# A change to a kernel

A Trainium2 kernel in raw Bass. Each change is traced through the code before it is run; then its result is given, and at the end why.

## The inputs

From the reference program:

~~~python
kernel_name = 'mk_hybrid_d1_jaxref_r8_7645d6'
~~~

The reference program's inputs, by name, type and shape:

~~~text
L0_attn_a_x: float32 [8, 256, 128]
L0_attn_a_Wq: float32 [128, 128]
L0_attn_a_Wk: float32 [128, 128]
L0_attn_a_Wv: float32 [128, 128]
L0_attn_a_Wo: float32 [128, 128]
L0_attn_b_qkv_w: float32 [384, 128]
L0_attn_b_qkv_b: float32 [384]
L0_attn_b_proj_w: float32 [128, 128]
L0_attn_b_proj_b: float32 [128]
L0_ffn_router_w: float32 [64, 128]
L0_ffn_e_bias: float32 [64]
L0_ffn_Wg: float32 [64, 128, 64]
L0_ffn_Wu: float32 [64, 128, 64]
L0_ffn_Wd: float32 [64, 64, 128]
L0_ffn_SWg: float32 [128, 128]
L0_ffn_SWu: float32 [128, 128]
L0_ffn_SWd: float32 [128, 128]
~~~

## The kernel

This version passes the check below. Parts that the changes do not touch are left out, as marked.

~~~python
from contextlib import ExitStack
import concourse.bass as bass
from concourse import mybir
F32 = mybir.dt.float32
F32R = mybir.dt.float32r
ALU = mybir.AluOpType
ACT = mybir.ActivationFunctionType
AX_X = mybir.AxisListType.X
P = 128
B, N = 8, 256
T = B * N
TILES = T // P
H, HD = 16, 8
E, I = 64, 64
PAIRS = E // 2
GROUPS = 4
GT = T // GROUPS
GTILES = GT // P
LT = 2 * GTILES
UNITS = H // 2
CHUNKS = H // 4
MT = N // P
UC = 2 * MT * N
VW = 32
VH = HD + 1
VB = H * VH + VW - VH + 1
# ... lines 27 to 29 left out
BIG = float(2 ** 100)
FF_TOK = 512
FF_STEPS = T // FF_TOK
FF_PAIR = 2 * FF_TOK
# ... lines 34 to 39 stand in the diff
ROUTE_PAD = 7680
C_ID, C_HS, C_ROT, C_COS, C_SIN, C_END = 0, 128, 144, 272, 784, 1296
class Steps:
    def __init__(self, eng, sem):
# ... lines 44 to 49 left out
class RouteTiles:
    def __init__(self, sb, f):
        def tile(name, *shape):
            return sb(f"{name}_{f}", [P, *shape])
        self.sc = [tile(f"sc{g}", LT, E) for g in range(2)]
        self.sfc = tile("sfc", LT, E)
# ... lines 56 to 63 left out
        self.mk = tile("mk", LT, E)
        self.k8 = tile("k8", LT, 8)
        self.mr = tile("mr", LT, E)
        self.wsel = tile("wsel", LT, E)
        self.wsum = tile("wsum", LT)
        self.wrec = tile("wrec", LT)
        self.coef = tile("coef", LT, E)
def hybrid(nc, x, consts, wA, wB, bqk, brow, rwT, wexp, out):
# ... lines 72 to 74 left out
    c_d = nc.dram_tensor("routing_coefficients", [E, T], F32, kind="Internal").ap()
    o_d = nc.dram_tensor("heads_by_row", [CHUNKS - 1, 4, VH, T], F32, kind="Internal").ap()
    with ctx:
# ... lines 78 to 84 left out
        eb_s = keep("eb_s", [P, E])
        rw_s = keep("rw_s", [P, E])
# ... lines 87 to 93 left out
        sel = keep("sel", [P, 4, CHUNKS, 32], F32R)
# ... lines 95 to 98 left out
        vt = keep("vt", [P, TILES, VB])
        ps = ctx.enter_context(nc.psum_tensor("ps", [P, 8 * 512], F32))
        def bank(n, k=1):
            return ps[:, 512 * n:512 * (n + k)]
        with ExitStack() as att:
            def sb(name, shape, dt=F32):
                return att.enter_context(nc.sbuf_tensor(name, shape, dt))
            qt = sb("qt", [P, CHUNKS, T], F32R)
            kt = sb("kt", [P, CHUNKS, T], F32R)
            with ExitStack() as att_a:
                def sa(name, shape, dt=F32):
                    return att_a.enter_context(nc.sbuf_tensor(name, shape, dt))
                gk = sa("gk", [P, CHUNKS, T], F32R)
# ... lines 112 to 139 left out
                osb = sa("osb", [P, CHUNKS, N])
                rden = sa("rden", [P, MT, H])
                otok = sa("otok", [P, MT, P])
                oT = sa("oT", [P, N])
        with ExitStack() as late:
# ... lines 145 to 154 left out
            with ExitStack() as att_b:
# ... lines 156 to 176 left out
                o_all = sb_("o_all", [P, CHUNKS, T])
                wr = sb_("wr", [P, CHUNKS, 2 * UC])
# ... lines 179 to 182 left out
            with ExitStack() as ffn:
# ... lines 184 to 194 left out
                with ExitStack() as rtr:
# ... lines 196 to 203 left out
                    f_xT = [sr(f"f_xT{g}", [P, GT]) for g in range(GROUPS)]
# ... lines 205 to 212 left out
                route = [route_0, RouteTiles(sb, 1)]
# ... lines 214 to 262 left out
        s_oTs = sem("oT_ready")
        s_wo = sem("projection_in_psum")
        s_ores = sem("attention_added")
# ... lines 266 to 276 left out
        s_mx = sem("b_max_read")
# ... lines 278 to 282 left out
        s_q2 = sem("b_shifted_q_ready")
        s_s2 = sem("b_shifted_in_psum")
        s_e = sem("b_weights_ready")
        s_bpv = sem("b_pv_in_psum")
        s_bev = sem("b_pv_copied")
# ... lines 288 to 295 left out
        s_fxnT = sem("f_xnT_in_psum")
        s_fxT = sem("f_xT_ready")
# ... lines 298 to 300 left out
        s_lg = sem("logits_in_psum")
        s_sc = sem("scores_ready")
# ... lines 303 to 327 left out
        def lap(f, i, g):
            return GROUPS * f + 2 * i + g + 1
        def group(i, g, width=GT):
            return bass.ds(i * (2 * width) + g * width, width)
        def tok(s, m=0, n=N):
            return slice(s * N + m, s * N + m + n)
        def side(g):
            return 3 * (g % 2)
        def score_bank(h):
# ... lines 337 to 342 stand in the diff
        def gtok(g):
            return slice(g * GT, (g + 1) * GT)
        @block.sync
        def _(sp):
# ... lines 347 to 357 left out
            sp.dma_start(eb_s[:, :], brow[0:1, 2 * P:2 * P + E].broadcast_to([P, E])).then_inc(s_in, 16)
# ... lines 359 to 377 left out
            def store_coefs(f, i):
                for g in range(2):
                    sp.wait_ge(s_ch, lap(f, i, g) + CR_GRP)
# ... lines 381 to 419 left out
            for c in range(CHUNKS - 1):
                sp.wait_ge(s_bev, 4 * (c + 1))
                for j in range(4):
                    sp.dma_start(o_d[c, j, :, :], o_all[32 * j:32 * j + VH, c, :]).then_inc(s_ost, 16)
# ... lines 424 to 429 left out
            sp.wait_ge(s_q2, 2 * B)
# ... lines 431 to 434 left out
            sp.wait_ge(s_oTs, B + CHUNKS)
# ... lines 436 to 445 left out
        def _(pe):
# ... lines 447 to 578 left out
            def pv(v, s, c, w, out, keys=range(MT)):
                for mt in keys:
                    for j in range(4):
                        h = 4 * c + j
                        col = (j * MT + mt) * N
                        last = mm(out[rows(j), :],
                                  v[:, MT * s + mt, h * VH:h * VH + VW], w[:, col:col + N],
                                  start=(mt == 0), stop=(mt == MT - 1), tile_position=(0, 32 * j))
                return last
# ... lines 588 to 603 left out
            def o_token_major(s, half=None):
                pe.wait_ge(s_ev, s + 1 if half != 1 else s + 2)
                if s >= 1 and half != 1:
                    pe.wait_ge(s_ores, s)
# ... lines 608 to 617 left out
            def o_projected(s):
                pe.wait_ge(s_oTs, s + 1)
# ... lines 620 to 622 left out
            def samples_a():
                diff(0)
                recip(0)
                for s in range(B):
                    for u in range(UNITS):
# ... lines 628 to 634 left out
                        if 2 <= s:
                            if u == 1:
                                o_token_major(s - 2)
                            elif u == 3:
                                o_transposed(s - 2)
                            elif u == 5:
# ... lines 641 to 644 left out
                pv_a(B - 2, CHUNKS - 1, 1)
                pe.wait_ge(s_X, B * UNITS)
                f_transposed(0, 0, 0)
                o_token_major(B - 2)
                f_transposed(0, 0, 1)
                pe.wait_ge(s_in, 16 * 4)
                logits(0, 0, 0)
                o_transposed(B - 2)
                logits(0, 0, 1)
# ... lines 654 to 660 left out
                f_transposed(0, 1, 0)
                o_transposed(B - 1)
                o_projected(B - 1)
                logits(0, 1, 0)
                pe.wait_ge(s_ores, B)
                f_transposed(0, 1, 1)
                logits(0, 1, 1)
            def rope_tables():
                pe.wait_ge(s_perm, 1)
                pe.wait_ge(s_xh, lap(0, 1, 0))
# ... lines 671 to 711 left out
            def prepare_b():
                keep_busy(0, 14)
# ... lines 714 to 717 left out
                for g in range(GROUPS):
                    if g + 1 < GROUPS:
                        project_b(g + 1)
                    else:
# ... lines 722 to 724 left out
                        keep_busy(2, 8)
# ... lines 726 to 728 left out
                    else:
                        keep_busy(2, 3)
# ... lines 731 to 734 left out
            def keep_busy(n, k):
                for _ in range(k):
                    mm(bank(n), sel[:, S_QH].rearrange("p c r -> p (c r)"), sel[:, :].rearrange("p s c r -> p (s c r)"))
            def b_score_step(U, nt, i):
                s, c, j0 = unit_b(U)
                return mm(bank(score_bank(2 * U + i))[:, nt * N:(nt + 1) * N], b_qt[rows(j0 + i), c, tok(s, nt * P, P)],
                          b_kt[rows(j0 + i), c, tok(s)], tile_position=(32 * (j0 + i), 0))
            def b_shifted_step(U, mt, i):
# ... lines 743 to 749 stand in the diff
                    pe.wait_ge(s_outL, 4 * GROUPS + 2)
                    pe.wait_ge(s_outR, 3 * GROUPS + 2)
                elif V == 4:
                    pe.wait_ge(s_outL, 4 * GROUPS + 4)
                    pe.wait_ge(s_outR, 3 * GROUPS + 4)
                elif V == UNITS:
                    pe.wait_ge(s_outL, 6 * GROUPS)
                    pe.wait_ge(s_outR, 5 * GROUPS)
                if shifted and U % (UNITS // 2) == 0:
                    pe.wait_ge(s_q2, U // (UNITS // 2) + 1)
                if shifted and U >= 2:
                    pe.wait_ge(s_e, 2 * U - 2)
                if 0 <= U < 12:
# ... lines 763 to 768 stand in the diff
                    if shifted and i == 1 and U >= 1:
                        pe.wait_ge(s_e, 2 * U - 1)
                    for half in range(MT):
                        if scores:
# ... lines 773 to 778 left out
                                last.then_inc(s_s2, 1)
            def b_max_transposed(s):
                pe.wait_ge(s_ms, s + 1)
                if s == 0:
# ... lines 783 to 792 stand in the diff
            def b_max_selected(s, half):
                if half == 0:
                    pe.wait_ge(s_mr, s + 1)
                else:
                    pe.wait_ge(s_q2, 2 * s + 1)
                for c in range(2):
                    last = mm(bank(7)[:, c * N:(c + 1) * N], mxs[:, 2 * half + c, :], mxT[:, :])
                last.then_inc(s_mq, 1)
            def b_max_step(V):
                s, at = (V - UNITS) // UNITS, (V - UNITS) % UNITS
                if V >= UNITS and at == 0:
                    b_max_transposed(s)
                elif V >= UNITS and at in (1, 2):
                    b_max_selected(s, at - 1)
            def pv_b(C, half):
# ... lines 808 to 815 stand in the diff
                for V in range(2, AHEAD):
                    b_tiles(-1, V)
                    b_max_step(V)
                    if V >= AHEAD - 3:
                        keep_busy(3, 6)
                for U in range(B * UNITS + 3):
                    V = U + AHEAD
# ... lines 823 to 831 left out
            def token_major(half, n):
                for r in range(8):
                    last = pe.transpose(bank(n + r // 4)[:, r % 4 * P:(r % 4 + 1) * P],
                                        o_all[:, 3, :].rearrange("p (l r) -> p r l", r=16)[:, 8 * half + r, :], ident)
# ... lines 836 to 839 left out
                last.then_inc(s_oT, 1)
            def projected(c, n):
                pe.wait_ge(s_oTs, B + c + 1)
                for j in range(4):
# ... lines 844 to 896 stand in the diff
                else:
                    pe.wait_ge(s_fxn, lap(f, i, g))
                for j in range(GTILES):
                    if (f, i, g) == (0, 1, 1) and j == GTILES // 2:
                        pe.wait_ge(s_fxn, lap(f, i, g))
                    xn_g = first_xn[g] if (f, i) == (0, 0) else f_xn[2 * i + g]
                    last = pe.transpose(bank(normal_bank(f, i, g))[:, j * P:(j + 1) * P], xn_g[:, j, :], ident)
                last.then_inc(s_fxnT, 1)
            def logits(f, i, g):
                pe.wait_ge(s_fxT, lap(f, i, g))
                for j in range(GTILES):
                    last = mm(logit_bank(f, i, g)[:, j * E:(j + 1) * E], f_xT[2 * i + g][:, j * P:(j + 1) * P],
                              rw_s[:, :])
                last.then_inc(s_lg, 1)
            def coefs_transposed(f, i):
                pe.wait_ge(s_cf, 2 * f + i + 1)
                for g in range(2):
                    for j in range(GTILES):
                        last = pe.transpose(bank(2 * g + 1)[0:E, j * P:(j + 1) * P],
                                            route[f].coef[:, g * GTILES + j, :], ident)
# ... lines 917 to 927 left out
            def prepare_f(f):
                if f == 1:
                    pe.wait_ge(s_ores, B + CHUNKS)
                    pe.wait_ge(s_sc, lap(f, 1, 1))
# ... lines 932 to 935 left out
                pe.wait_ge(s_sc, lap(f, 1, 1))
                pe.wait_ge(s_xh, lap(f, 1, 1))
# ... lines 938 to 944 left out
                pe.wait_ge(s_ch, lap(f, 0, 1) + CR_GRP)
                coefs_transposed(f, 1)
                for g in range(2):
                    pe.wait_ge(s_ch, lap(f, 1, g) + CR_GRP)
# ... lines 949 to 1003 left out
        def _(act):
# ... lines 1005 to 1009 left out
            def xT_a(g):
                act.wait_ge(s_xnT, g + 1)
                act.activation(xT[g % 2][:, :], bank(6 + g % 2), ACT.Copy).then_inc(s_xT, 1)
            def squares_a(g):
# ... lines 1014 to 1017 left out
                act.activation(sqk[:, :], bank(SLOTS[g % 2] + 1), ACT.Square, scale=-0.5).then_inc(s_sq, 1)
            def highs_a(g):
                act.activation(qh[g][:, :], bank(SLOTS[g % 2]), ACT.Copy)
                act.activation(kh[g][:, :], bank(SLOTS[g % 2] + 1), ACT.Copy).then_inc(s_hi, 1)
# ... lines 1022 to 1035 left out
            def right_a(g, n):
                act.wait_ge(s_selR, 3 * g + n + 1)
                to = (qt, kt, gk)[n][:, 2:4, gtok(g)]
                if n == 2:
                    act.activation(to, pair(1), ACT.Copy).then_inc(s_outR, 1)
                else:
                    act.activation(to, pair((1, 3)[n]), ACT.Identity, bias=(qbias, kbias)[n][:, 0:1]).then_inc(s_outR, 1)
            def select_a(g, both):
# ... lines 1044 to 1055 left out
                act.activation(gk[:, 0:2, gtok(g)], pair(0), ACT.Copy).then_inc(s_outL, 1)
# ... lines 1057 to 1059 left out
                act.activation(gq[:, gtok(g)], bank(SLOTS[2]), ACT.Copy).then_inc(s_outL, 1)
# ... lines 1061 to 1081 left out
            def samples_a():
                def by_product(C):
                    return C >= CHUNKS and C % 2 == 0
                def log(C):
                    w = rr[:, C % RR, :]
                    act.wait_ge(s_S, C + 1)
                    if by_product(C):
                        act.activation(w, w, ACT.Ln, scale=2.0, bias=one_c[:, 0:1]).then_inc(s_L, 1)
                    else:
                        act.activation(w, w, ACT.Ln).then_inc(s_L, 1)
                def exp(C):
                    w = rr[:, C % RR, :]
                    act.wait_ge(s_L, C + 1)
                    act.activation(w, w, ACT.Exp, scale=-1.0 if by_product(C) else -2.0).then_inc(s_W, 1)
                for U in range(UNITS):
                    at = slice(U % 2 * UC, (U % 2 + 1) * UC)
                    act.wait_ge(s_X, U + 1)
                    act.activation(rr[:, U // 2, at], xr[:, U // 2, at], ACT.Sqrt, bias=one_c[:, 0:1])
                    last = act.activation(xr[:, U // 2, at], xr[:, U // 2, at], ACT.Sqrt)
                    if U % 2 == 1:
                        last.then_inc(s_R, 1)
                for s in range(B):
                    first = CHUNKS * s
                    for C in range(first, first + CHUNKS) if s >= 1 else ():
                        w, xw = rr[:, C % RR, :], xr[:, C % XR, :]
                        if by_product(C):
                            if C == (B - 1) * CHUNKS - 2:
                                f_norm_std(0, 0)
                                f_norm_std(0, 1)
                            act.wait_ge(s_P, (C - CHUNKS) // 2 + 1)
# ... lines 1112 to 1123 left out
                    if s == B - 1:
                        f_norm_rstd(0, 2)
                        logit_exps(0, 0)
# ... lines 1127 to 1130 left out
            def rope_tables():
                act.wait_ge(s_nat, 1)
                act.wait_ge(s_sgn, 1)
                act.activation(cos_s[:, :], bank(0), ACT.Copy)
                act.activation(sin_s[:, :], bank(2), ACT.Copy, scale=sgn[:, 0:1])
                act.activation(b2[:, :, :], bank(4)[:, 0:4].rearrange("p (r k) -> p r k", k=2), ACT.Copy
                               ).then_inc(s_natc, 1)
            def norm_apply_b(g):
# ... lines 1139 to 1141 left out
                for j in range(GTILES):
                    last = act.activation(b_xn[g % 2][:, j, :], X[:, g * GTILES + j, :], ACT.Identity,
                                          bias=b_off[g][:, j:j + 1], scale=rstd[g][:, j:j + 1])
                last.then_inc(s_xn, 1)
            def xT_b(g):
                act.wait_ge(s_xnT, GROUPS + g + 1)
                act.activation(b_xT[g % 2][:, :], bank(2), ACT.Copy).then_inc(s_xT, 1)
            def highs_b(g):
                for k, hi in enumerate((b_qh, b_kh)):
                    act.wait_ge(s_rope, 2 * g + k + 1)
                    last = act.activation(hi[g % 2][:, :], rope[k][:, :], ACT.Copy)
                last.then_inc(s_hi, 1)
            def select_q_b(g):
                act.wait_ge(s_selL, 4 * GROUPS + 2 * g + 1)
                act.activation(b_qt[:, 0:2, gtok(g)], bank(4, 2).rearrange("p (c n) -> p c n", c=2), ACT.Copy
                               ).then_inc(s_outL, 1)
                if g == GROUPS - 1:
                    act.wait_ge(s_selR, 5 * GROUPS - 1)
                    act.activation(b_qt[:, 2:4, gtok(g)], bank(6, 2).rearrange("p (c n) -> p c n", c=2), ACT.Copy
# ... lines 1161 to 1185 left out
                    if g + 2 < GROUPS:
                        xT_b(g + 2)
                    select_k_b(g)
            def samples_b():
# ... lines 1190 to 1196 stand in the diff
                        act.wait_ge(s_mq, 2 * s)
                    act.activation(mxT[:, :], bank(7)[:, 0:N], ACT.Copy).then_inc(s_mr, 1)
                act.preload_act_table_set("natural_log_exp_and_others")
                max_rows(0)
                for U in range(B * UNITS + 3):
                    C = U // 2
                    if U < B * UNITS:
                        if C >= CHUNKS:
                            act.wait_ge(s_bpv, C - CHUNKS + 1)
                        for h in (2 * U, 2 * U + 1):
                            act.wait_ge(s_s2, h + 1)
                            act.activation(wr[:, C % CHUNKS, h % 4 * MT * N:(h % 4 + 1) * MT * N], bank(shifted_bank(h)),
                                           ACT.Exp, scale=SCALE_B).then_inc(s_e, 1)
                    if U % UNITS == 5 and U < (B - 1) * UNITS:
# ... lines 1211 to 1236 stand in the diff
            def f_norm_rstd(f, g):
                act.wait_ge(s_fstat, GROUPS * f + g + 1)
                st.do(act.activation(std[g][:, :], mv[g][:, :, 1], ACT.Ln, bias=eps_s[:, 0:1]))
                st.sync()
                act.activation(rstd[g][:, :], std[g][:, :], ACT.Exp, scale=-0.5).then_inc(s_fstd, 1)
# ... lines 1242 to 1265 stand in the diff
            def f_norm_apply_group(f, g, tiles=range(GTILES)):
                act.wait_ge(s_foff, GROUPS * f + g + 1)
                for j in tiles:
                    last = act.activation(f_xn[g][:, j, :], X[:, g * GTILES + j, :], ACT.Identity,
                                          bias=f_off[g][:, j:j + 1], scale=rstd[g][:, j:j + 1])
                last.then_inc(s_fxn, 1)
            def f_norm_copy_group(f, i, g):
                act.wait_ge(s_fxnT, lap(f, i, g))
                act.activation(f_xT[2 * i + g][:, :], bank(spare(f, i, g)), ACT.Copy).then_inc(s_fxT, 1)
# ... lines 1275 to 1283 stand in the diff
                    score(f, i, g)
            def coef_copies(f, i):
                for g in range(2):
                    act.wait_ge(s_cT, lap(f, i, g))
                    act.wait_ge(s_cst[g], 16 * (2 * f + i) + CR_SCR)
                    act.activation(cT[g][:, :], bank(2 * g + 1)[0:E, :], ACT.Copy).then_inc(s_ch, 1)
            def silu(n, c, sg_used):
                act.wait_ge(s_g, n + 1)
                if sg_used is not None:
                    act.wait_ge(s_h1, sg_used)
                act.activation(sg[c % 2][:, :], bank(4 + 2 * (c % 2)), ACT.Silu).then_inc(s_sg, 1)
            def prepare_f(f):
                if f == 0:
# ... lines 1297 to 1300 left out
                    f_norm_rstd(f, 3)
                    act.preload_act_table_set("sigmoid_and_others")
                    score(f, 1, 0)
                    act.wait_ge(s_fxT, GROUPS)
                    f_high(3)
# ... lines 1306 to 1312 left out
            def experts(f):
                s0 = (PAIRS + 1) * FF_STEPS * f
                def high(m, ring):
                    act.wait_ge(s_h, m + (1 + CR_H))
                    act.wait_ge(s_yd, m + (CR_YD - 3))
                    act.activation(hh[ring][:, :], hf[ring % 2][:, :], ACT.Copy).then_inc(s_hh, 1)
# ... lines 1319 to 1333 left out
                for c in range(FF_STEPS):
                    act.wait_ge(s_yd, end - 1 + c // 2 + CR_YD)
                    act.activation(yT[:, c * FF_TOK:(c + 1) * FF_TOK], bank(c), ACT.Copy).then_inc(s_yT, 1)
# ... lines 1337 to 1350 left out
            act.wait_ge(s_oTs, B + CHUNKS)
# ... lines 1352 to 1358 left out
        def _(pool):
# ... lines 1360 to 1394 left out
            def prepare_a():
# ... lines 1396 to 1401 left out
                pool.memset(vt[:, :, :], 1.0).then_inc(s_vone, 1)
            def samples_a():
                for C in range(CHUNKS * B):
                    if C == CHUNKS * (B - 1):
# ... lines 1406 to 1445 left out
            def max_split(s):
                pool.wait_ge(s_mx, 2 * UNITS * (s + 1))
# ... lines 1448 to 1459 left out
            def samples_b():
                xb = X[:, :, :]
                for s in range(B):
                    max_split(s)
                    if s == 1:
                        pool.wait_ge(s_q2, 4)
                        pool.tensor_tensor(xb, xb, pb_s[:, :].unsqueeze(1).broadcast_to([P, TILES, P]), ALU.add
# ... lines 1467 to 1473 stand in the diff
            def f_norm_apply_b(g):
                pool.wait_ge(s_foff, GROUPS + g + 1)
                for j in range(GTILES):
                    last = pool.tensor_scalar(f_xn[g][:, j, :], X[:, g * GTILES + j, :], rstd[g][:, j:j + 1],
                                              f_off[g][:, j:j + 1], ALU.mult, ALU.add)
                last.then_inc(s_fxn, 1)
# ... lines 1480 to 1504 left out
            pool.wait_ge(s_S, CHUNKS * B)
# ... lines 1506 to 1519 left out
        def _(dve):
# ... lines 1521 to 1621 left out
            def step(*instructions):
                st.do(instructions[-1])
                st.sync()
            def tiles(op):
# ... lines 1626 to 1634 stand in the diff
                step(dve.reciprocal(sc[:, :, :], sc[:, :, :]))
            def route_bests(f, i):
                r = route[f]
                dve.wait_ge(s_sc, lap(f, i, 1))
                step(dve.tensor_tensor(r.sfc[:, :, :], r.sc[i][:, :, :],
                                       eb_s[:, :].unsqueeze(1).broadcast_to([P, LT, E]), ALU.add))
# ... lines 1641 to 1643 left out
            def route_groups(f, i):
                r = route[f]
                for k, w in ((0, 2), (1, 1)):
                    t, s2 = r.top[k], r.second[k]
                    step(dve.tensor_tensor(r.top[k + 1][:, :, :], t[:, :, 0:w], t[:, :, w:2 * w], ALU.max),
                         dve.tensor_tensor(r.lesser[k][:, :, :], t[:, :, 0:w], t[:, :, w:2 * w], ALU.min),
                         dve.tensor_tensor(r.second[k + 1][:, :, :], s2[:, :, 0:w], s2[:, :, w:2 * w], ALU.max))
                    step(dve.tensor_tensor(r.second[k + 1][:, :, :], r.second[k + 1][:, :, :], r.lesser[k][:, :, :],
                                           ALU.max))
                step(dve.tensor_tensor(r.gs[:, :, 0:8], r.top[2][:, :, :].rearrange("p (t k) e -> p t (k e)", k=8),
                                       r.second[2][:, :, :].rearrange("p (t k) e -> p t (k e)", k=8), ALU.add))
            def route_masks(f, i):
                r = route[f]
# ... lines 1657 to 1659 left out
            def route_masked(f):
                r = route[f]
                step(dve.tensor_tensor(r.mk[:, :, :].rearrange("p t (g e) -> p (t g) e", e=8), r.by_group,
                                       r.gm[:, :, :].rearrange("p t g -> p (t g)").unsqueeze(2)
                                       .broadcast_to([P, LT * 8, 8]), ALU.mult))
                step(dve.tensor_scalar(r.mk[:, :, :], r.mk[:, :, :], 0.0, None, ALU.add))
                tiles(lambda j: dve.max(r.k8[:, j, :], r.mk[:, j, :]))
            def route_marked(f):
                r = route[f]
                tiles(lambda j: dve.match_replace(r.mr[:, j, :], r.k8[:, j, :], r.mk[:, j, :], -BIG))
            def route_weights(f, i):
                r = route[f]
                step(dve.scalar_tensor_tensor(r.wsel[:, :, :], r.mr[:, :, :], -BIG, r.sc[i][:, :, :],
                                              ALU.is_equal, ALU.mult))
            def route_sums(f):
                r = route[f]
                step(dve.tensor_reduce(r.wsum[:, :], r.wsel[:, :, :], AX_X, ALU.add))
                step(dve.tensor_scalar(r.wsum[:, :], r.wsum[:, :], 1e-20, None, ALU.add))
                step(dve.reciprocal(r.wrec[:, :], r.wsum[:, :]))
            def route_coefs(f, i):
                r = route[f]
                if i == 1:
                    dve.wait_ge(s_cT, lap(f, 0, 1))
                dve.scalar_tensor_tensor(r.coef[:, :, :], r.wsel[:, :, :], ROUTE_SCALE,
                                         r.wrec[:, :].unsqueeze(2).broadcast_to([P, LT, E]),
                                         ALU.mult, ALU.mult).then_inc(s_cf, 1)
            def route_experts(f, i):
                route_masked(f)
                route_marked(f)
                route_weights(f, i)
                route_sums(f)
                route_coefs(f, i)
            def marks(f):
                st.do(dve.memset(route[f].gs[:, :, 8:12], BIG))
            def lows(f, i):
                for g in range(2):
                    dve.wait_ge(s_xh, lap(f, i, g))
                    dve.tensor_tensor(xl[:, group(i, g)], f_xT[2 * i + g][:, :], xh[:, group(i, g)],
                                      ALU.subtract).then_inc(s_xl, 1)
# ... lines 1699 to 1708 left out
            def f_copies_here(g):
                dve.wait_ge(s_fxnT, g + 1)
                dve.tensor_copy(f_xT[g][:, :], bank(2 * g)).then_inc(s_fxT, 1)
                dve.tensor_copy(xh[:, group(0, g)], bank(2 * g)).then_inc(s_xh, 1)
            def f_lows_here(g):
                dve.wait_ge(s_fxT, g + 1)
                dve.wait_ge(s_xh, g + 1)
                dve.tensor_tensor(xl[:, group(0, g)], f_xT[g][:, :], xh[:, group(0, g)], ALU.subtract).then_inc(s_xl, 1)
            def rope_signs():
                first = ident.rearrange("p (h d) -> p h d", d=HD)[:, :, 0:HD // 2]
                st.do(dve.tensor_reduce(halves[:, :], first, AX_X, ALU.add))
                st.sync()
                st.do(dve.tensor_reduce(sgn[:, :], halves[:, :], AX_X, ALU.add))
                st.sync()
# ... lines 1723 to 1734 stand in the diff
                    dve.wait_ge(s_D, U + 1)
                    if U % 2 == 0 and C >= XR:
                        dve.wait_ge(s_S, C - XR + 1)
                    at = slice(U % 2 * UC, (U % 2 + 1) * UC)
                    dve.tensor_scalar(xr[:, C % XR, at], bank(0, 2), 0.0, None, ALU.max).then_inc(s_N, 1)
                def ratio(U):
                    C = U // 2
                    at = slice(U % 2 * UC, (U % 2 + 1) * UC)
                    dve.wait_ge(s_G, U + 1)
                    dve.wait_ge(s_N, U + 1)
                    dve.scalar_tensor_tensor(xr[:, C % XR, at], bank(2, 2), R_MAX, xr[:, C % XR, at],
# ... lines 1746 to 1752 left out
                def copy_out(s):
                    dve.wait_ge(s_pv, CHUNKS * (s + 1))
                    if s >= 1:
                        dve.wait_ge(s_oP, s)
                    dve.tensor_copy(osb[:, :, :], bank(4, 2).rearrange("p (c n) -> p c n", c=CHUNKS)).then_inc(s_ev, 1)
                def copy_half(s, half):
                    dve.wait_ge(s_pv, CHUNKS * s + 2 * (half + 1))
# ... lines 1760 to 1762 left out
                def normalise(s):
                    dve.wait_ge(s_oP, s + 1)
                    raw = bank(6, 2).rearrange("p (m h x) -> p m h x", m=MT, x=32)
                    st.do(dve.reciprocal(rden[:, :, :], raw[:, :, :, HD]))
                    st.sync()
                    if s >= 1:
                        dve.wait_ge(s_oT, s)
                    dve.tensor_tensor(otok[:, :, :].rearrange("p m (h d) -> p m h d", d=HD), raw[:, :, :, 0:HD],
                                      rden[:, :, :].unsqueeze(3).broadcast_to([P, MT, H, HD]), ALU.mult
                                      ).then_inc(s_on, 1)
                def transposed(s):
# ... lines 1774 to 1776 left out
                    dve.tensor_copy(oT[:, :], bank(6)[:, 0:N]).then_inc(s_oTs, 1)
                def residual(s):
                    dve.wait_ge(s_wo, s + 1)
                    xg = X[:, MT * s:MT * (s + 1), :]
                    dve.tensor_tensor(xg, xg, bank(7)[:, 0:N].rearrange("p (m d) -> p m d", d=P), ALU.add
                                      ).then_inc(s_ores, 1)
                for s in range(B):
                    for u in range(UNITS):
                        U = s * UNITS + u
                        if s in (B - 4, B - 3) and u == 7:
                            dve.wait_ge(s_ores, s - 1)
                            norm_stats(0, s - (B - 4), s_fstat)
                        elif s == B - 1 and u == 4:
# ... lines 1790 to 1792 left out
                        if s >= 2:
                            if u == 1:
                                copy_out(s - 2)
                            elif u == 3:
                                normalise(s - 2)
                            elif u == 5:
                                transposed(s - 2)
                            elif u == 6:
                                residual(s - 2)
                        ratio(U)
                        if s >= 1 and u in (3, 5):
                            product(CHUNKS * s + u - 3)
                copy_out(B - 2)
                f_copies_here(0)
                normalise(B - 2)
                f_copies_here(1)
                transposed(B - 2)
                residual(B - 2)
                dve.wait_ge(s_ores, B - 2)
# ... lines 1812 to 1816 left out
                sigmoids(0, 0)
                marks(0)
                copy_half(B - 1, 0)
                route_bests(0, 0)
                route_groups(0, 0)
                route_masks(0, 0)
                copy_half(B - 1, 1)
                route_masked(0)
                normalise(B - 1)
                route_marked(0)
                transposed(B - 1)
                route_weights(0, 0)
                route_sums(0)
                residual(B - 1)
                dve.wait_ge(s_ores, B)
# ... lines 1832 to 1840 left out
                route_coefs(0, 0)
                f_offset(0, 3)
                dve.wait_ge(s_fxnT, GROUPS)
                dve.tensor_copy(f_xT[3][:, :], bank(6)).then_inc(s_fxT, 1)
            def prepare_b():
# ... lines 1846 to 1854 left out
                def v_biased(g):
                    dve.wait_ge(s_v, GROUPS + g + 1)
                    dve.tensor_tensor(vt[:, g * GTILES:(g + 1) * GTILES, 0:H * VH]
# ... lines 1858 to 1890 left out
            def samples_b():
                def head_max(U):
                    c, j0 = U % UNITS // 2, 2 * (U % 2)
                    for i in range(2):
                        dve.wait_ge(s_s1, 2 * U + i + 1)
                        dve.tensor_reduce(mx[U // UNITS % 2][:, c, j0 + i, :], bank(score_bank(2 * U + i)).rearrange("p (t m) -> p t m", t=MT),
                                          AX_X, ALU.max).then_inc(s_mx, 1)
                def shift(s, half):
# ... lines 1899 to 1903 left out
                    dve.tensor_tensor(q2[s % 2][:, cs, :], bank(7).rearrange("p (c n) -> p c n", c=2),
                                      b_qt[:, chunk, tok(first, 0, 2 * N)].rearrange("p (c n) -> p c n", c=2),
                                      ALU.add).then_inc(s_q2, 1)
                def normalise(c):
                    dve.wait_ge(s_old, 64 * (c + 1))
                    den = b_rden[c % 2][:, :, :].rearrange("p r j -> p j r")
                    st.do(dve.reciprocal(den, b_rows[:, :, HD, :]))
                    st.sync()
                    if c >= 2:
                        dve.wait_ge(s_oT, B + c - 1)
                    dve.tensor_tensor(b_otok[c % 2][:, :, :].rearrange("p j (r d) -> p j r d", d=HD),
                                      b_rows[:, :, 0:HD, :].rearrange("p j x r -> p j r x"),
                                      den.unsqueeze(3).broadcast_to([P, 4, 16, HD]), ALU.mult).then_inc(s_on, 1)
# ... lines 1917 to 1926 left out
                def residual(c, n):
                    dve.wait_ge(s_wo, B + c + 1)
                    xg = X[:, 4 * c:4 * (c + 1), :]
                    dve.tensor_tensor(xg, xg, bank(n).rearrange("p (t d) -> p t d", d=P), ALU.add
                                      ).then_inc(s_ores, 1)
                def stats_of(g):
                    dve.wait_ge(s_ores, B + g + 1)
                    norm_stats(0, g, s_fstat)
                def offset(g):
                    dve.wait_ge(s_fstd, GROUPS + g + 1)
                    dve.scalar_tensor_tensor(f_off[g][:, :], mv[g][:, :, 0], -1.0, rstd[g][:, :],
                                             ALU.mult, ALU.mult).then_inc(s_foff, 1)
                def copy_xT(g, n):
                    dve.wait_ge(s_fxnT, GROUPS + g + 1)
                    dve.tensor_copy(f_xT[g][:, :], bank(n)).then_inc(s_fxT, 1)
                for V in range(B * UNITS):
                    if 2 * UNITS <= V and V % UNITS == 0:
                        dve.wait_ge(s_ms, V // UNITS - 1)
                    head_max(V)
# ... lines 1946 to 1981 stand in the diff
                dve.scalar_tensor_tensor(b_off[g][:, :], mv[g][:, :, 0], -1.0, rstd[g][:, :],
                                         ALU.mult, ALU.mult).then_inc(s_boff, 1)
            def experts(f):
# ... lines 1985 to 2019 left out
                def residual(c):
                    dve.wait_ge(s_yP, FF_STEPS * f + c + 1)
                    xg = X[:, c * GTILES:(c + 1) * GTILES, :]
                    dve.tensor_tensor(xg, xg, bank(4 + c).rearrange("p (t d) -> p t d", d=P),
                                      ALU.add).then_inc(s_res, 1)
                if f == 1:
                    for c in range(FF_STEPS):
                        residual(c)
# ... lines 2028 to 2031 left out
                residual(0)
                for c in range(2):
                    dve.wait_ge(s_res, c + 1)
                    norm_stats(1, c, s_stat)
                    residual(c + 1)
                    b_offset(c)
                residual(3)
# ... lines 2039 to 2052 left out
            dve.wait_ge(s_ores, B + CHUNKS)
# ... lines 2054 to 2065 left out
def _constants():
# ... lines 2067 to 2071 left out
    half = HD // 2
# ... lines 2073 to 2078 left out
    pos = (np.arange(GT) % N).astype(np.float32)
# ... lines 2080 to 2118 left out
~~~

## The check

Each version is built for the chip and then run in the instruction-level simulator with its race detector on. The run must end, and the outputs must be finite and agree with the reference within bounds. A version can fail by a data race, a semaphore race, a deadlock, NaN or inf, wrong values, a read of memory that it has not written, or a refusal by the build. The simulator fills memory that was never written with NaN and refuses most reads of bytes that still belong to an earlier tile. The race detector takes semaphore waits and drains, with what follows from them, as order. Queue order serves between TensorE's matmuls and transposes, except in the row-tile case below; on another engine it does not order a compute instruction's write after an earlier compute instruction's read, whatever the distance. It also counts as data races, when nothing orders them, two engines on one PSUM bank and 32-partition quadrant, reads included; two matmuls from different row tiles of one tiling mode into one bank and quadrant; and two Pool instructions in which different Q7 cores both read or both write the same 16 partitions, the cores being counted from each operand's start partition. A wait on an engine's compute instruction covers its earlier compute instructions. Most reads of SBUF or PSUM bytes last written under another tensor's name are refused, padding included.

## Change 1, to the kernel above

~~~diff
--- before.py
+++ after.py
@@ -34,6 +34,7 @@
 FF_PAIRS = (PAIRS + 1) * FF_STEPS // 2
 SCALE_B = HD ** -0.5
 AHEAD = UNITS + 3
+LAST_PAIRS = 26
 CR_GRP, CR_SCR = 2, 16
 CR_WS, CR_HL, CR_H, CR_YD = 1, 2, 5, 5
 ROUTE_SCALE = 2.5
@@ -337,6 +338,15 @@
             return h % 3
         def shifted_bank(h):
             return 3 + h % 3
+        def spare(f, i, g):
+            return 4 * (i if f == 0 else 1 - i) + 2 * g
+        def logit_bank(f, i, g):
+            if f == 0:
+                return bank(spare(f, i, g) + 1)[:, 0:GTILES * E]
+            n, at = ((0, 0), (1, 0), (1, 0), (1, 1))[2 * i + g]
+            return bank(n)[:, at * GTILES * E:(at + 1) * GTILES * E]
+        def pair_bank(n):
+            return 2 if 2 * n >= LAST_PAIRS and n % 2 else 6
         def unit_b(U):
             G = U // UNITS
             return 4 * (G % 2) + U % UNITS // 2, G // 2, 2 * (U % 2)
@@ -743,7 +753,8 @@
                 s, c, j0 = unit_b(U)
                 return mm(bank(shifted_bank(2 * U + i))[:, mt * N:(mt + 1) * N], b_kt[rows(j0 + i), c, tok(s, mt * P, P)],
                           q2[U // UNITS % 2][rows(j0 + i), s % 4, :], tile_position=(32 * (j0 + i), 0))
-            WAITS_FOR_PATH = {39: 4, 46: 3, 47: 4, 55: 4, 62: 3, 63: 4}
+            WAITS_FOR_PATH = {39: 4, 46: 3, 47: 4, 54: 4, 57: 2, 58: 3}
+            TAIL_FILL = {55: 1, 56: 1, 57: 1, 58: 1, 60: 1, 62: 1, 63: 1, 64: 2, 65: 2, 66: 2}
             def b_tiles(U, V):
                 shifted, scores = 0 <= U < B * UNITS, V < B * UNITS
                 if V == 0:
@@ -763,6 +774,8 @@
                     keep_busy(shifted_bank(2 * U), 2)
                 elif V in WAITS_FOR_PATH:
                     keep_busy(shifted_bank(2 * U), WAITS_FOR_PATH[V])
+                elif U in TAIL_FILL:
+                    keep_busy(shifted_bank(2 * U), TAIL_FILL[U])
                 for i in range(2):
                     if scores and 2 * V + i >= 3:
                         pe.wait_ge(s_mx, 2 * V + i - 2)
@@ -783,10 +796,12 @@
                     pe.wait_ge(s_outR, 5 * GROUPS)
                 else:
                     pe.wait_ge(s_q2, 2 * s)
-                if s in (4, 6):
-                    pe.wait_ge(s_oTs, B + s // 2 - 1)
-                elif s in (5, 7):
-                    pe.wait_ge(s_ores, B + s // 2 - 1)
+                if s == 4:
+                    pe.wait_ge(s_oTs, B + 1)
+                elif s in (5, 6):
+                    pe.wait_ge(s_ores, B + s - 4)
+                elif s == 7:
+                    pe.wait_ge(s_fxT, GROUPS + 2)
                 for nt in range(MT):
                     last = pe.transpose(bank(7)[:, nt * P:(nt + 1) * P], mtok[:, nt, :].bitcast(F32), ident)
                 last.then_inc(s_mT, 1)
@@ -808,8 +823,11 @@
                 s, c, _ = unit_b(2 * C)
                 pe.wait_ge(s_e, 4 * (C + 1))
                 if C % 2 == 0 and half == 0 and C >= 2:
-                    pe.wait_ge(s_bev, C // 2)
-                last = pv(vt, s, c, wr[:, C % CHUNKS, :], bank(6)[:, C % 2 * N:(C % 2 + 1) * N], (half,))
+                    if C == LAST_PAIRS:
+                        pe.wait_ge(s_mx, 2 * B * UNITS - 2)
+                    else:
+                        pe.wait_ge(s_bev, C // 2 if C < LAST_PAIRS else C // 2 - 1)
+                last = pv(vt, s, c, wr[:, C % CHUNKS, :], bank(pair_bank(C // 2))[:, C % 2 * N:(C % 2 + 1) * N], (half,))
                 if half == MT - 1:
                     last.then_inc(s_bpv, 1)
             def samples_b():
@@ -844,53 +862,52 @@
                     last = mm(bank(n)[:, j * P:(j + 1) * P], b_oT[c % 2][:, j * P:(j + 1) * P], wo_b[:, :])
                 last.then_inc(s_wo, 1)
             def b_path_step(V):
-                if V in (38, 54):
-                    c = (V - 38) // 16
+                if V in (38, 53):
+                    c = (V - 38) // 15
                     pe.wait_ge(s_q2, 2 * (V // UNITS))
                     pe.wait_ge(s_on, B + c + 1)
                     transposed(c, 7)
-                elif V in (43, 59):
+                elif V in (43, 55):
+                    projected((V - 43) // 12, 7)
+                elif V == 59:
                     pe.wait_ge(s_q2, 2 * (V // UNITS))
-                    projected((V - 43) // 16, 7)
+                    f_transposed(1, 0, 0)
+                elif V == 61:
+                    pe.wait_ge(s_fxT, GROUPS + 1)
+                    f_transposed(1, 0, 1)
             def b_tail_step(U):
                 if U == 53:
                     pe.wait_ge(s_mx, 2 * B * UNITS - 1)
-                    f_transposed(1, 0, 0)
-                elif U == 55:
+                    logits(1, 0, 0)
+                elif U == 54:
                     pe.wait_ge(s_mx, 2 * B * UNITS)
-                    f_transposed(1, 0, 1)
-                elif U == 56:
-                    logits(1, 0, 0)
-                elif U == 57:
                     logits(1, 0, 1)
                 elif U == 59:
                     pe.wait_ge(s_q2, 2 * B)
                     pe.wait_ge(s_on, B + 3)
                     transposed(2, 7)
                 elif U == 61:
+                    pe.wait_ge(s_sc, lap(1, 0, 1))
                     projected(2, 1)
             def last_of_b():
                 pe.wait_ge(s_bev, 2 * B)
                 token_major(0, 2)
                 token_major(1, 4)
+                keep_busy(6, 2)
+                pe.wait_ge(s_oTs, B + 3)
+                f_transposed(1, 1, 0)
+                keep_busy(6, 2)
                 pe.wait_ge(s_on, B + 5)
                 transposed(3, 2)
-                keep_busy(4, 3)
-                projected(3, 3)
-                f_transposed(1, 1, 0)
                 pe.wait_ge(s_ores, B + 3)
                 logits(1, 1, 0)
-                keep_busy(4, 4)
+                projected(3, 3)
+                keep_busy(4, 6)
                 f_transposed(1, 1, 1)
                 keep_busy(4, 3)
                 logits(1, 1, 1)
             def normal_bank(f, i, g):
-                return spare(f, i, g) if f == 0 else (0, 1, 7, 6)[2 * i + g]
-            def logit_bank(f, i, g):
-                at = bank(spare(f, i, g) + 1) if f == 0 else bank(i)[:, g * GTILES * E:(g + 1) * GTILES * E]
-                return at[:, 0:GTILES * E]
-            def spare(f, i, g):
-                return 4 * (i if f == 0 else 1 - i) + 2 * g
+                return spare(f, i, g) if f == 0 else (7, 7, 7, 6)[2 * i + g]
             def f_transposed(f, i, g):
                 if (f, i, g) == (0, 1, 1):
                     pe.wait_ge(s_fxh, 1)
@@ -1190,7 +1207,7 @@
                 def copy_out(n):
                     s, c, _ = unit_b(4 * n)
                     act.wait_ge(s_bpv, 2 * (n + 1))
-                    act.activation(o_all[:, c, tok(s, 0, 2 * N)], bank(6), ACT.Copy).then_inc(s_bev, 1)
+                    act.activation(o_all[:, c, tok(s, 0, 2 * N)], bank(pair_bank(n)), ACT.Copy).then_inc(s_bev, 1)
                 def max_rows(s):
                     act.wait_ge(s_mT, s + 1)
                     if s >= 1:
@@ -1211,26 +1228,30 @@
                         max_rows((U + 3) // UNITS)
                     if U >= 6 and U % 4 == 2:
                         copy_out((U - 6) // 4)
-                    if U in (27, 43):
-                        o_transposed_b((U - 27) // 16, 7)
-                    elif U == 37:
-                        f_norm_rstd(1, 0)
-                    elif U == 52:
-                        f_norm_rstd(1, 1)
-                    elif U == 58:
-                        logit_exps(1, 0)
+                    if U in (27, 42):
+                        o_transposed_b((U - 27) // 15, 7)
+                    elif U in (37, 47):
+                        f_norm_rstd(1, (U - 37) // 10)
+                    elif U in (48, 50):
+                        copy_xT((U - 48) // 2)
+                    elif U in (54, 55):
+                        logit_exps(1, 0, (U - 54,))
                     elif U == 60:
                         o_transposed_b(2, 7)
                     elif U == B * UNITS:
                         f_norm_rstd(1, 2)
-            def logit_exps(f, i):
-                act.wait_ge(s_lg, lap(f, i, 1))
+            def copy_xT(g):
+                act.wait_ge(s_fxnT, GROUPS + g + 1)
+                act.activation(f_xT[g][:, :], bank(7), ACT.Copy).then_inc(s_fxT, 1)
+                act.wait_ge(s_fxT, GROUPS + g + 1)
+                f_high(g)
+            def logit_exps(f, i, groups=range(2)):
+                act.wait_ge(s_lg, lap(f, i, groups[-1]))
                 if f == 0:
                     act.wait_ge(s_S, CHUNKS * B - 1)
-                for g in range(2):
-                    at = bank(spare(f, i, g) + 1) if f == 0 else bank(i)[:, g * GTILES * E:(g + 1) * GTILES * E]
+                for g in groups:
                     act.activation(route[f].sc[i][:, g * GTILES:(g + 1) * GTILES, :].rearrange("p t e -> p (t e)"),
-                                   at[:, 0:GTILES * E], ACT.Exp, scale=-1.0).then_inc(s_sc, 1)
+                                   logit_bank(f, i, g), ACT.Exp, scale=-1.0).then_inc(s_sc, 1)
             def o_transposed_b(c, n):
                 act.wait_ge(s_oT, B + c + 1)
                 act.activation(b_oT[c % 2][:, :], bank(n), ACT.Copy).then_inc(s_oTs, 1)
@@ -1242,24 +1263,14 @@
             def f_high(g):
                 act.activation(xh[:, gtok(g)], f_xT[g][:, :], ACT.Copy).then_inc(s_xh, 1)
             def last_of_b():
-                act.wait_ge(s_fxT, GROUPS + 2)
-                f_high(0)
-                f_high(1)
+                copy_xT(2)
                 o_transposed_b(3, 2)
-                act.wait_ge(s_fxnT, GROUPS + 3)
-                act.activation(f_xT[2][:, :], bank(7), ACT.Copy).then_inc(s_fxT, 1)
                 f_norm_rstd(1, 3)
-                act.wait_ge(s_fxT, GROUPS + 3)
-                f_high(2)
                 f_norm_apply_group(1, 3)
                 act.preload_act_table_set("sigmoid_and_others")
-                act.wait_ge(s_fxnT, 2 * GROUPS)
-                act.activation(f_xT[3][:, :], bank(6), ACT.Copy).then_inc(s_fxT, 1)
-                scores(1, 1)
                 act.wait_ge(s_fxT, 2 * GROUPS)
                 f_high(3)
-            def spare(f, i, g):
-                return 4 * (i if f == 0 else 1 - i) + 2 * g
+                scores(1, 1)
             def f_norm_std(f, g):
                 act.wait_ge(s_fstat, GROUPS * f + g + 1)
                 act.activation(std[g][:, :], mv[g][:, :, 1], ACT.Sqrt, bias=eps_s[:, 0:1]).then_inc(s_fstd, 1)
@@ -1275,9 +1286,8 @@
                 act.activation(xh[:, group(i, g)], bank(spare(f, i, g)), ACT.Copy).then_inc(s_xh, 1)
             def score(f, i, g):
                 act.wait_ge(s_lg, lap(f, i, g))
-                at = bank(spare(f, i, g) + 1) if f == 0 else bank(i)[:, g * GTILES * E:(g + 1) * GTILES * E]
                 act.activation(route[f].sc[i][:, g * GTILES:(g + 1) * GTILES, :].rearrange("p t e -> p (t e)"),
-                               at[:, 0:GTILES * E], ACT.Sigmoid).then_inc(s_sc, 1)
+                               logit_bank(f, i, g), ACT.Sigmoid).then_inc(s_sc, 1)
             def scores(f, i):
                 act.wait_ge(s_lg, lap(f, i, 1))
                 for g in range(2):
@@ -1467,7 +1477,8 @@
                                            ).then_inc(s_pbx, 1)
                     elif s == 5:
                         f_norm_apply_b(0)
-                f_norm_apply_b(1)
+                    elif s == 6:
+                        f_norm_apply_b(1)
                 pool.wait_ge(s_q2, 2 * B)
                 prepare_experts(1)
                 f_norm_apply_b(2)
@@ -1626,9 +1637,9 @@
                 for j in range(LT):
                     last = op(j)
                 step(last)
-            def sigmoids(f, i):
-                sc = route[f].sc[i]
-                dve.wait_ge(s_sc, lap(f, i, 1))
+            def sigmoids(f, i, g=None):
+                sc = route[f].sc[i] if g is None else route[f].sc[i][:, g * GTILES:(g + 1) * GTILES, :]
+                dve.wait_ge(s_sc, lap(f, i, 1 if g is None else g))
                 if f == 0:
                     dve.wait_ge(s_S, CHUNKS * B - 1)
                 step(dve.tensor_scalar(sc[:, :, :], sc[:, :, :], BIG, 1.0, ALU.min, ALU.add))
@@ -1723,12 +1734,13 @@
                 dve.tensor_scalar(sgn[:, :], sgn[:, :], -2.0, 1.0, ALU.mult, ALU.add).then_inc(s_sgn, 1)
             def prepare_f(f):
                 if f == 1:
-                    route_experts(f, 0)
+                    lows(f, 1)
                 route_bests(f, 1)
                 route_groups(f, 1)
                 route_masks(f, 1)
                 route_experts(f, 1)
-                lows(f, 1)
+                if f == 0:
+                    lows(f, 1)
             def samples_a():
                 def clamp(U):
                     C = U // 2
@@ -1946,36 +1958,40 @@
                     s, at = V // UNITS - 1, V % UNITS
                     if at in (1, 2) and s >= 0:
                         shift(s, at - 1)
-                    if V in (37, 53):
-                        normalise((V - 37) // 16)
-                    elif V in (44, 60):
+                    if V in (37, 52):
+                        normalise((V - 37) // 15)
+                    elif V in (44, 55):
                         if V == 44:
                             dve.wait_ge(s_pbx, 1)
-                        residual((V - 44) // 16, 7)
-                    elif V in (45, 61):
-                        stats_of((V - 45) // 16)
-                    elif V == 52:
-                        offset(0)
-                offset(1)
-                copy_xT(0, 0)
+                        residual((V - 44) // 11, 7)
+                    elif V in (45, 56):
+                        stats_of((V - 45) // 11)
+                    elif V in (50, 59):
+                        offset((V - 50) // 9)
+                lows(1, 0)
                 shift(B - 1, 0)
+                marks(1)
+                sigmoids(1, 0, 0)
                 shift(B - 1, 1)
-                copy_xT(1, 1)
-                marks(1)
                 normalise(2)
-                sigmoids(1, 0)
+                sigmoids(1, 0, 1)
                 route_bests(1, 0)
-                route_groups(1, 0)
                 residual(2, 1)
                 stats_of(2)
+                route_groups(1, 0)
+                offset(2)
                 route_masks(1, 0)
                 normalise_last(0)
                 normalise_last(1)
-                offset(2)
+                route_masked(1)
                 residual(3, 3)
                 stats_of(3)
-                lows(1, 0)
+                route_marked(1)
                 offset(3)
+                route_weights(1, 0)
+                route_sums(1)
+                copy_xT(3, 6)
+                route_coefs(1, 0)
             def b_offset(g):
                 norm_scale(1, g)
                 st.sync()
~~~

### Trace

1. Hunks in order.
- Names: `LAST_PAIRS = 26`. `pair_bank(n)` gives bank 2 for n = 13 and 15, otherwise 6. `logit_bank` for f=1 is bank 0, then bank 1, with (1,1,0) and (1,1,1) in the two halves of bank 1.
- `WAITS_FOR_PATH` and `TAIL_FILL`: filler matmuls into shifted banks 3..5.
- `b_max_transposed`: s=4 waits `s_oTs`, s=5,6 wait `s_ores`, s=7 waits `s_fxT`.
- `pv_b`: bank 2 or 6, guarded by `s_mx` or `s_bev`.
- `b_path_step`: transposes at V=38,53; projections at 43,55 without the `s_q2` wait; bank 7 f transposes at 59,61.
- `b_tail_step`, PE `last_of_b`, `normal_bank`: logits at U=53,54; banks 7,7,7,6.
- ACT: `copy_out`, `copy_xT` (bank 7), per-group `logit_exps`, shorter `last_of_b`, `score`.
- Pool: `f_norm_apply_b(1)` moves to s=6. DVE: per-group sigmoids, moved `lows`, retimed path steps, reordered tail.

2. `pair_bank`. Bank 2 is also a score bank (`h % 3`). Its last head is 125 (125 % 3 = 2), and the head_max read of it brings `s_mx` to 126. C=26 waits `2 * B * UNITS - 2` = 126, which closes that. C=28 (n=14, bank 6) waits `s_bev` 13, so n=12 has been copied. C=30 (n=15, bank 2) waits 14, so n=13 has been copied. ACT reads the same `pair_bank(n)`.

3. Logits. Bank 0's last head is 126 (`s_mx` 127, waited at U=53). Bank 1's is 127 (128, waited at U=54). `projected(2, 1)` overwrites bank 1 after `s_sc` reaches `lap(1, 0, 1)` = 4+0+1+1 = 6, i.e. after ACT's second exp read. `logits(1, 1, 0)` waits `s_ores` B+3, after the residual read. Bank 1 is covered throughout.

4. Bank 7 at the late end. At V=59 PE waits `s_q2` 14, the value after shift(6,1) on DVE at V=58. V=61 waits `s_fxT` 5, after ACT's copy. V=64 (s=7) waits `s_fxT` 6. U=59 waits `s_q2` 16. `f_transposed(1, 1, 0)` comes after `s_oTs` B+3. Each previous reader is named by a wait.

5. Does the chain into V=59 deadlock? `s_fxn` 5 comes from Pool at s=5, after `s_foff` 5 (DVE V=50), after `s_fstd` 5 (ACT U=37), after stats at V=45. V=61 needs `s_fxn` 6: offset(1) at V=59, ACT rstd at U=47, stats at V=56, residual at V=55, PE projection at V=55 (U=44), ACT copy at U=42, PE transpose at V=53 (U=42), normalise at V=52. Every arrow points back to an earlier or equal unit, so there is no cycle. In the tail, normalise(2) follows sigmoids(1,0,0), whose `s_sc` 5 comes from ACT U=54 and PE U=53, all before PE's wait at U=59.

6. Bank 7 at V=43. The new line is `elif V in (43, 55): projected((V - 43) // 12, 7)`; the removed companion was `pe.wait_ge(s_q2, 2 * (V // UNITS))`, which is 10 at V=43. Who used bank 7 just before? `b_max_transposed(4)` at V=40, then `b_max_selected(4, 0)` at V=41 and `b_max_selected(4, 1)` at V=42, which writes all of `bank(7)`. DVE reads that in shift(4,1), in its trip V=42 (s = 42//8 - 1 = 4, at = 2). That read increments `s_q2` from 9 to 10. Does anything else hold PE until then?

7. PE waits by V=43 (U=32), one at a time.
- `projected(0, 7)` itself waits `s_oTs` B+1, raised by ACT at U=27, long before.
- `if shifted and U % (UNITS // 2) == 0` applies at U=32 and asks `s_q2` for 32//4+1 = 9. That is shift(4,0), not shift(4,1).
- Scores wait `s_mx` for 2·43+i-2, i.e. 84 and 85. DVE's trip 42 raises 85 and 86 in `head_max(42)` and only then calls `shift`. A value of 87 would cover the shift; 85 does not.
- `s_e` waits (62, 63) and `pv_b`'s `s_e` and `s_bev` waits concern ACT. ACT's exps follow `s_s2` and its `max_rows(s)` waits `s_mT` and `s_mq`, which do not carry `s_q2` 10.
- The next `s_q2` demand for 10 is at U=36 (V=47), or V=48.

8. So `projected(0, 7)` writes bank 7, all 128 partitions (j = 0..3 fills 512 columns), with nothing ordering it after DVE's read of bank 7 in shift(4,1). The Trainium skill's PSUM page says that two engines on one bank and quadrant at once collide, and that the hardware neither arbitrates nor stalls. Overwriting would also corrupt the shift maxima. Lines 823 to 831, the loop's calls, are left out; no printed line closes this.

9. Is V=55 harmed by the same removal? `s_q2` 12 was waited at V=53 (2·(53//8) = 12), no max step falls at 54 or 55, and `projected` waits `s_oTs` B+2. That position is safe, so only V=43 is exposed.

10. Remaining places. In `last_of_b`, `token_major` and `keep_busy(6, 2)` follow `s_bev` 16, after every copy out of banks 2 and 6. `keep_busy(4, 6)` and `projected(3, 3)` follow `s_on` B+5. Increments of `s_fxT` at f=1 go ACT 5, 6, 7, then DVE 8; DVE's copy waits `s_fxnT` 8, which follows ACT's apply of group 3, issued after `copy_xT(2)`. These are ordered. `copy_xT(3, 6)` comes after offset(3), which that chain needs, so it can finish.

11. Forecast: the tail rearrangement holds up, and no hang or unwritten read appears. The missing `s_q2` 10 at V=43 leaves a PE write and a DVE read of bank 7 unordered. A detector that counts only waits and drains, with what follows from them, as order between two engines should report it as a data race, whatever the timing. The remaining doubt is a wait in the unprinted loop lines.

Verdict before the run: it fails with a data race (chance of passing: 17 in 100).

### Result

The version failed with a data race.

~~~text
PsumBankConflict: PSUM bank conflict (core 0): DVE READ(ps) and the earlier PE WRITE(ps) both use PSUM bank 7, partitions 0-31, and nothing orders them: the earlier instruction is PE instruction #3014 and engine DVE is only synchronized with PE instructions through #2999.
Prior Instruction I-3222 :  PE Matmult out=[dt.float32@ps_set+3840:[[4096, 128], [1, 128]]] in=[dt.float32@wo_b_set:[[128, 128], [1, 128]], dt.float32@b_oT0_set+256:[[512, 128], [1, 128]]] start_tensor_calc=True stop_tensor_calc=True tile_size=(128, 128) tile_position=(0, 0) 
Current Instruction I-7336 : DVE TensorTensor wait:S[b_shifted_in_psum]>=48 out=[dt.float32r@q20_set+512:[[1024, 128], [1, 512]]] in=[dt.float32@ps_set+3584:[[4096, 128], [1, 512]], dt.float32r@b_qt_set+4608:[[8192, 128], [1, 512]]] op=AluOpType.add  update:S[b_shifted_q_ready]++1
~~~

## Trying a fix

Steps 6 to 8 already found it. I-3222, PE #3014, is a matmul of `projected(0, 7)` at V=43; I-7336 is DVE's `shift(4, 1)`, which raises `s_q2` to 10. Kept beside it: `TAIL_FILL` at U=64 and 65 needs `s_e` 126 and 128 before refilling banks 5 and 4.

~~~diff
--- before.py
+++ after.py
@@ -776,4 +776,5 @@
                     keep_busy(shifted_bank(2 * U), WAITS_FOR_PATH[V])
                 elif U in TAIL_FILL:
+                    pe.wait_ge(s_e, min(2 * U - 2, 2 * B * UNITS))
                     keep_busy(shifted_bank(2 * U), TAIL_FILL[U])
                 for i in range(2):
@@ -869,4 +870,5 @@
                     transposed(c, 7)
                 elif V in (43, 55):
+                    pe.wait_ge(s_q2, 2 * (V // UNITS))
                     projected((V - 43) // 12, 7)
                 elif V == 59:
~~~

At V=43 the wait asks `s_q2` for 10, the increment of the read itself; at V=55 it asks for 12, already waited at V=53. The filler wait asks for 126 at U=64 and 128 later, which ACT raises at U=62 and 63 from matmuls PE has already issued, so neither wait closes a cycle. The doubt is a second fault behind the first, in the rearranged tail or in an unprinted line. Chance of passing: 81 in 100.

The patched version passed the check.

The run confirms that the two hunks together pass the check; the patched version was not run on a chip. The `s_q2` wait cures the reported fault and gives up the overlap of PE with `shift(4, 1)` at V=43; at V=55 it adds nothing. The `s_e` wait is not proven by this run: that the fillers are issued at U=64 and 65 with no such wait before them is a guess at left-out loop lines.

## Why change 1 failed

The rule is from the check and the Trainium skill's PSUM page: a PE write and a DVE access to one bank and quadrant must be ordered. Before the change, `pe.wait_ge(s_q2, 2 * (V // UNITS))` in the projection branch supplied that order at V=43.

A chip is exposed too: the PSUM page says the hardware does not arbitrate, so overlap raises a collision error, and an early write replaces the operands of the shift (not run).

The trace in hindsight. The forecast was right, by the real cause. Steps 6 to 8 decided it, and they hold. The result settles step 11's doubt: nothing in the left-out loop lines orders the pair. Step 9's claim that V=55 is safe holds too. One gap: step 1 lists `TAIL_FILL`, but no step tests its entries at U=64 to 66, where `shifted` is false and the `s_e` waits of `b_tiles` drop out. The patched version adds an `s_e` wait before these fillers, but the calls are left out and the failing run stops earlier, so whether they were a second fault remains open.

To carry over. When a schedule change moves branches that share a PSUM bank, list the waits in each old branch and check that every new branch is still ordered after the bank's last reader, by its own wait or by an earlier one; a wait on an increment issued just before that read on the same engine does not cover it.
